# A change to a kernel

A Trainium2 kernel in raw Bass. Each change is traced through the code before it is run; then its result is given, and at the end why.

## The inputs

From the reference program:

~~~python
kernel_name = 'mk_sandwich_d1_jaxref_r4_2a57c9'
_drawn_inputs = setup_inputs
def setup_inputs(seed: int=0):
    np.random.seed(seed)
    _w = jnp.asarray
    def _L0_attn_setup():
        import math
        import jax, jax.numpy as jnp
        import numpy as np
        NUM_HEAD = 16
        BLOCK_SIZE = 512
        def get_slopes(n):
            def pow2(n):
                start = 2 ** (-2 ** (-(math.log2(n) - 3)))
                return [start * start ** i for i in range(n)]
            if math.log2(n).is_integer():
                return pow2(n)
            c = 2 ** math.floor(math.log2(n))
            return pow2(c) + get_slopes(2 * c)[0::2][:n - c]
        key = jax.random.key(seed)
        ks = jax.random.split(key, 5)
        B, T, C = (4, 512, 256)
        x = jax.random.normal(ks[0], (B, T, C), dtype=jnp.float32)
        Wq = 0.02 * jax.random.normal(ks[1], (C, C), dtype=jnp.float32)
        Wk = 0.02 * jax.random.normal(ks[2], (C, C), dtype=jnp.float32)
        Wv = 0.02 * jax.random.normal(ks[3], (C, C), dtype=jnp.float32)
        Wo = 0.02 * jax.random.normal(ks[4], (C, C), dtype=jnp.float32)
        return {'x': x, 'Wq': Wq, 'Wk': Wk, 'Wv': Wv, 'Wo': Wo}
    _L0_attn_in = _L0_attn_setup()
    def _L0_ffn_setup():
        import jax, jax.numpy as jnp
        import numpy as np
        B, S, H, I, E, TOP_K = (1, 512, 256, 512, 8, 2)
        key = jax.random.key(seed)
        ks = jax.random.split(key, 6)
        x = jax.random.normal(ks[0], (B, S, H), dtype=jnp.float32)
        Wr = jax.random.normal(ks[1], (H, E), dtype=jnp.float32) * (1.0 / np.sqrt(H))
        br = jnp.zeros((E,), dtype=jnp.float32)
        W1 = jax.random.normal(ks[2], (E, H, I), dtype=jnp.float32) * (1.0 / np.sqrt(H))
        W3 = jax.random.normal(ks[3], (E, H, I), dtype=jnp.float32) * (1.0 / np.sqrt(H))
        W2 = jax.random.normal(ks[4], (E, I, H), dtype=jnp.float32) * (1.0 / np.sqrt(I))
        return {'x': x, 'Wr': Wr, 'br': br, 'W1': W1, 'W3': W3, 'W2': W2}
    _L0_ffn_in = _L0_ffn_setup()
    _d = {'L0_attn_x': _L0_attn_in['x'], 'L0_attn_Wq': _L0_attn_in['Wq'], 'L0_attn_Wk': _L0_attn_in['Wk'], 'L0_attn_Wv': _L0_attn_in['Wv'], 'L0_attn_Wo': _L0_attn_in['Wo'], 'L0_ffn_Wr': _L0_ffn_in['Wr'], 'L0_ffn_br': _L0_ffn_in['br'], 'L0_ffn_W1': _L0_ffn_in['W1'], 'L0_ffn_W3': _L0_ffn_in['W3'], 'L0_ffn_W2': _L0_ffn_in['W2']}
    _x0 = _d['L0_attn_x']
    _d['L0_attn_x'] = jax.random.normal(jax.random.fold_in(jax.random.key(seed), 1), (1, 4096, 256), dtype=_x0.dtype)
    del _x0
    return _d
def setup_inputs(seed=0):
    import zlib
    import numpy as np
    out = dict(_drawn_inputs(seed))
    spreads = {'L0_ffn_br': (0.0, 0.1)}
    factors = {}
    for name, (base, spread) in spreads.items():
        noise = np.random.default_rng([zlib.crc32(name.encode()), seed]).standard_normal(out[name].shape)
        drawn = base * np.exp(spread * noise) if base else spread * noise
        out[name] = jnp.asarray(drawn.astype(out[name].dtype))
    for name, factor in factors.items():
        out[name] = (out[name] * factor).astype(out[name].dtype)
    return out
~~~

## The kernel

This version passes the check below. Parts that the changes do not touch are left out, as marked.

~~~python
from contextlib import ExitStack
import concourse.bass as bass
from concourse import mybir
ALU = mybir.AluOpType
ACT = mybir.ActivationFunctionType
AX = mybir.AxisListType
F32 = mybir.dt.float32
BF16 = mybir.dt.bfloat16
I32 = mybir.dt.int32
U32 = mybir.dt.uint32
P = 128
T, C = 4096, 256
NH, HD = 16, 16
E, FF, TOPK = 8, 512, 2
KC = C // P
CH = 512
NCH = T // CH
TPC = CH // P
NT = T // P
G, HPG = 4, 4
# ... lines 21 to 25 left out
PROD = len(Q_PARTS) * HD
MAXROW = PROD
ROWS = PROD + 6
# ... lines 29 to 33 left out
def host_constants():
# ... lines 35 to 41 left out
    k_rows = np.ones((G, 6, HPG, T), bf16)
    for n, part in enumerate((high, mid, low)):
        k_rows[:, 3 + n] = part.reshape(G, HPG, T)
    q_rows = np.zeros((6, HPG, CH), bf16)
# ... lines 46 to 65 left out
def project_phase(nc, x, wq, wk, wv, eye, q_parts, k_parts, v_aug):
    with ExitStack() as ctx:
# ... lines 68 to 78 left out
        xnT = kit.sb("p_xnT", [P, KC, CH])
        rest = kit.sb("p_rest", [P, CH])
        parts = [kit.sb(f"p_parts{s}", [P, 4, 3, CH], BF16) for s in range(2)]
        v_st = [kit.sb(f"p_v{s}", [P, TPC, NH, 32]) for s in range(2)]
        xT_ps = kit.ps("p_xT_ps", [P, KC, CH])
        qk_ps = kit.ps("p_qk_ps", [P, 4, CH])
# ... lines 85 to 108 left out
        def _(pool):
# ... lines 110 to 118 left out
            for w, raw in zip(w_sb, w_raw):
                for k in range(KC):
                    last = pool.tensor_copy(w[:, k, :].rearrange("p (g d h) -> p g h d", g=G, d=HD),
                                            raw[:, k, :].rearrange("p (g h d) -> p g h d", g=G, d=HD))
            last.then_inc(weights_ordered, 1)
        @block.sync
        def _(sp):
            for s in range(2):
                sp.dma_start(x_sb[s][:], x[s * CH:(s + 1) * CH, :].rearrange("(j p) c -> p j c", p=P)).then_inc(
                    x_in[s], 16)
            with sp.Fori(0, NCH // 2) as it:
                for s in range(2):
# ... lines 131 to 133 left out
                    nxt = (n + 2) % NCH
                    sp.dma_start(x_sb[s][:], x[bass.ds(nxt * CH, CH), :].rearrange(
                        "(j p) c -> p j c", p=P)).then_inc(x_in[s], 16)
                    for t in range(4):
# ... lines 138 to 140 left out
                        for gg in range(2):
                            dst = store[2 * (t % 2) + gg, 0:PART_ROWS, :, bass.ds(n * CH, CH)].rearrange(
# ... lines 143 to 147 left out
                    sp.dma_start(v_aug[bass.ds(n * CH, CH), :].rearrange("(j p) f -> p j f", p=P),
# ... lines 149 to 154 left out
        def _(dve):
# ... lines 156 to 161 left out
                        last = nc.vector.bn_stats(stats[:, j, :], x_sb[s][:, j, :])
                    last.then_inc(ln, 1)
                    dve.wait_ge(ln, base + 1)
                    pass_wait(dve, passed)
                    for j in range(TPC):
                        last = nc.vector.bn_aggr(mv[:, j, :], stats[:, j, :])
                    last.then_inc(ln, 1)
                    dve.wait_ge(ln, base + 2)
                    nc.vector.tensor_scalar_add(var_eps[:], mv[:, :, 1], EPS).then_inc(var_ready, 1)
                    dve.wait_ge(std_ready, n + 1)
                    nc.vector.reciprocal(rstd[:], std[:]).then_inc(ln, 1)
                    dve.wait_ge(ln, base + 3)
                    dve.wait_ge(transposed, n + ONE)
                    for j in range(TPC):
                        last = nc.vector.tensor_scalar(xn[:, j, :], x_sb[s][:, j, :], mv[:, j, 0:1],
                                                       rstd[:, j:j + 1], ALU.subtract, ALU.mult)
                    last.then_inc(xn_ready, 1)
                    for t in range(4):
                        dve.wait_ge(high_ready, n * 4 + (t + 1))
                        nc.vector.scalar_tensor_tensor(
                            out=rest[:], in0=qk_ps[:, t, :], scalar=SCALE if t < 2 else 1.0,
                            in1=parts[s][:, t, 0, :], op0=ALU.mult, op1=ALU.subtract).then_inc(ln, 1)
                        dve.wait_ge(ln, base + 4 + 2 * t)
                        nc.vector.tensor_copy(parts[s][:, t, 1, :], rest[:]).then_inc(ln, 1)
                        dve.wait_ge(ln, base + 5 + 2 * t)
                        nc.vector.tensor_tensor(parts[s][:, t, 2, :], rest[:], parts[s][:, t, 1, :],
                                                ALU.subtract).then_inc(split_done, 1)
                        dve.wait_ge(split_done, n * 4 + (t + 1) + ONE)
        @block.scalar
        def _(act):
            act.wait_ge(v_ones, 1)
            with act.Fori(0, NCH // 2) as it:
                for s in range(2):
                    n = it * 2 + s
                    act.wait_ge(var_ready, n + 1)
                    nc.scalar.activation(std[:], var_eps[:], ACT.Sqrt).then_inc(std_ready, 1)
                    act.wait_ge(transposed, n + 1 + ONE)
                    act.wait_ge(v_done, n * 2 + ONE)
                    for k in range(KC):
                        last = nc.scalar.activation(xnT[:, k, :], xT_ps[:, k, :], ACT.Copy)
                    last.then_inc(xT_ready, 1)
                    act.wait_ge(qk_stored[s], it * (16 * STORES) + ONE)
                    for t in range(4):
                        act.wait_ge(qk_done, n * 4 + (t + 1))
                        nc.scalar.activation(parts[s][:, t, 0, :], qk_ps[:, t, :], ACT.Copy,
                                             scale=SCALE if t < 2 else 1.0).then_inc(high_ready, 1)
                    act.wait_ge(v_stored[s], it * 16 + ONE)
                    for u in range(2):
                        act.wait_ge(v_done, n * 2 + (u + 1) + ONE)
                        nc.scalar.activation(v_st[s][:, 2 * u:2 * u + 2, :, 0:HD],
                                             v_ps[:, u, :, :].rearrange("p j (h d) -> p j h d", h=NH),
                                             ACT.Copy).then_inc(v_ready, 1)
        @block.tensor
        def _(pe):
            pe.wait_ge(weights_in, 64)
            pe.wait_ge(weights_ordered, 1)
            with pe.Fori(0, NCH) as n:
                pe.wait_ge(xn_ready, n + 1)
                pe.wait_ge(xT_ready, n + ONE)
                for k in range(KC):
                    for j in range(TPC):
                        last = nc.tensor.transpose(xT_ps[:, k, j * P:(j + 1) * P],
                                                   xn[:, j, k * P:(k + 1) * P], ident[:])
                last.then_inc(transposed, 1)
                pe.wait_ge(xT_ready, n + 1 + ONE)
                pe.wait_ge(split_done, n * 4 + ONE)
                for t in range(4):
                    w, m = w_sb[t // 2], t % 2
                    for k in range(KC):
                        last = nc.tensor.matmul(qk_ps[:, t, :], w[:, k, m * P:(m + 1) * P], xnT[:, k, :],
                                                start=(k == 0), stop=(k == KC - 1))
                    last.then_inc(qk_done, 1)
                pe.wait_ge(v_ready, n * 2 + ONE)
                for j in range(TPC):
                    for k in range(KC):
                        last = nc.tensor.matmul(v_ps[:, j // 2, j % 2, :], xnT[:, k, j * P:(j + 1) * P],
                                                w_sb[2][:, k, :], start=(k == 0), stop=(k == KC - 1))
                    if j % 2:
                        last.then_inc(v_done, 1)
def chunk_steps(c):
# ... lines 242 to 265 stand in the diff
        probs = [kit.sb(f"a_p{s}", [P, HPG, CH]) for s in range(SLOTS_P)]
        o_sb = [kit.sb(f"a_o{s}", [P, CH]) for s in range(2)]
        ZEROS = 2048
        zeros = kit.sb("a_zeros", [P, ZEROS])
        ident = kit.sb("a_ident", [P, P], BF16)
        mask_q = kit.sb("a_mask_q", [P, P], BF16)
        mask_k = kit.sb("a_mask_k", [P, P], BF16)
        part_max = kit.sb("a_part_max", [P, TPC * HPG, NCH])
        neg_max = kit.sb("a_neg_max", [P, TPC, HPG])
        max_rest = kit.sb("a_max_rest", [P, TPC, HPG])
        max_cols = kit.sb("a_max_cols", [P, TPC, HPG, 32], BF16)
        st_ps = kit.ps("a_st_ps", [P, SLOTS_ST, CH])
        mx_ps = [kit.ps(f"a_mx_ps{s}", [P, 2, CH]) for s in range(2)]
        ot_ps = kit.ps("a_ot_ps", [P, CH])
        consts_in = kit.sem("a_consts_in")
        cols_zero = kit.sem("a_cols_zero")
        zeros_ready = kit.sem("a_zeros_ready")
        table_zeroed = kit.sem("a_table_zeroed")
        q_in = [kit.sem(f"a_q_in{s}") for s in range(SLOTS_Q)]
        k_in = [kit.sem(f"a_k_in{n}") for n in range(NCH)]
        v_in = [kit.sem(f"a_v_in{n}") for n in range(NCH)]
        scores_ready = kit.sem("a_scores_ready")
        probs_ready = kit.sem("a_probs_ready")
        pv_done = kit.sem("a_pv_done")
        o_copied = kit.sem("a_o_copied")
        o_stored = [kit.sem(f"a_o_stored{s}") for s in range(2)]
        max_ready = kit.sem("a_max_ready")
        max_reduced = kit.sem("a_max_reduced")
        max_step = kit.sem("a_max_step")
        cols_ready = kit.sem("a_cols_ready")
        turned = kit.sem("a_turned")
        rows_written = kit.sem("a_rows_written")
        passed = kit.sem("a_passed")
        from_one = (scores_ready, *o_stored, o_copied)
# ... lines 300 to 305 stand in the diff
            for r, part in enumerate(Q_PARTS):
                eng.dma_start(dst[r * HD:(r + 1) * HD, :, :],
                              q_parts[g, part * HD:(part + 1) * HD, :, tok]).then_inc(done, 16)
            eng.dma_start(dst[PROD:ROWS, :, :], q_rows).then_inc(done, 16)
        def load_k(eng, g, n):
            tok = slice(n * CH, (n + 1) * CH)
            for r0, r1 in ((0, 2 * HD), (2 * HD, PART_ROWS), (PART_ROWS, PROD)):
                eng.dma_start(k_sb[r0:r1, :, tok], k_parts[g, 0:r1 - r0, :, tok]).then_inc(k_in[n], 16)
            eng.dma_start(k_sb[PROD:ROWS, :, tok], k_rows[g, :, :, tok]).then_inc(k_in[n], 16)
            eng.dma_start(v_sb[:, n * TPC:(n + 1) * TPC, :],
                          v_aug[tok, :].rearrange("(b p) (g f) -> g p b f", p=P, g=G)[g]).then_inc(v_in[n], 16)
        @block.gpsimd
        def _(pool):
            start_at_one(pool, from_one)
            pool.dma_start(ident[:], masks[0]).then_inc(consts_in, 16)
            pool.dma_start(mask_q[:], masks[1]).then_inc(consts_in, 16)
            pool.dma_start(mask_k[:], masks[2]).then_inc(consts_in, 16)
            pool.memset(max_cols[:], 0.0).then_inc(cols_zero, 1)
            pool.memset(zeros[:], 0.0).then_inc(zeros_ready, 1)
            pool.wait_ge(zeros_ready, 1)
            flat = table.rearrange("(p r) c -> p (r c)", p=P)
            for f in range(0, flat.shape[1], ZEROS):
                pool.dma_start(flat[:, f:f + ZEROS], zeros[:]).then_inc(table_zeroed, 16)
            for dst, src in weight_loads:
                pool.dma_start(dst, src).then_inc(weights_in, 16)
            pool.wait_ge(table_zeroed, 16 * (TABLE * C // ZEROS))
        @block.sync
        def _(sp):
            def store_o(g, c):
# ... lines 335 to 351 stand in the diff
                    last_step = STEP0[NCH - 1] + TPC * (n + 1)
                    sp.wait_ge(scores_ready, g * UNITS + last_step * HPG + ONE)
                    pass_wait(sp, passed)
                    sp.wait_ge(pv_done, g * STEPS + last_step)
                    pass_wait(sp, passed)
                    load_k(sp, nxt, n)
                store_o(g, NCH - 1)
# ... lines 359 to 376 stand in the diff
                for hh in range(2):
                    h = 2 * hp + hh
                    last = nc.tensor.matmul(mx_ps[slot][:, hh, 0:width], q_sb[c % SLOTS_Q][0:ROWS, h, j * P:(j + 1) * P],
                                            k_sb[0:ROWS, h, kc * CH:kc * CH + width], start=True, stop=not diagonal)
                    if diagonal:
                        last = nc.tensor.matmul(mx_ps[slot][:, hh, width - P:width], ident[:], mask_q[:],
                                                start=False, stop=True)
                last.then_inc(max_ready, 1)
            def turn(slot):
                for j in range(TPC):
                    last = nc.tensor.matmul(mx_ps[slot][:, 0, j * P:(j + 1) * P],
# ... lines 388 to 407 stand in the diff
                    s = STEP0[c] + b
                    if b == 0:
                        pe.wait_ge(o_copied, g * NCH + c + ONE)
                    if b >= n and c == b // TPC and b % TPC == 0:
                        pe.wait_ge(v_in[c], (g + 1) * 16)
                    pe.wait_ge(probs_ready, g * UNITS + (s + 1) * HPG)
                    for h in range(HPG):
                        last = nc.tensor.matmul(ot_ps[32 * h:32 * h + 32, q0:CH], v_sb[:, b, 32 * h:32 * h + 32],
                                                probs[s % SLOTS_P][:, h, q0:CH], start=(b == 0),
                                                stop=(b == n + TPC - 1))
# ... lines 418 to 427 stand in the diff
                        u = STEP0[c] * HPG + i
                        j = b - TPC * c
# ... lines 430 to 438 stand in the diff
                        last.then_inc(scores_ready, 1)
                        if h == 2 and pending is not None:
# ... lines 441 to 483 stand in the diff
                        q0 = max(0, b - TPC * c) * P
                        act.wait_ge(scores_ready, g * UNITS + (s * HPG + h + 1) + ONE)
                        if h == 0 and s >= SLOTS_P:
                            act.wait_ge(pv_done, g * STEPS + (s - SLOTS_P + 1))
                        nc.scalar.activation(probs[s % SLOTS_P][:, h, q0:CH], st_ps[:, (s * HPG + h) % SLOTS_ST, q0:CH],
# ... lines 489 to 512 stand in the diff
                nc.vector.tensor_copy(max_cols[:, :, :, 0], neg_max[:]).then_inc(max_step, 1)
                dve.wait_ge(max_step, step + 2)
                nc.vector.tensor_tensor(max_rest[:], neg_max[:], max_cols[:, :, :, 0], ALU.subtract).then_inc(
                    max_step, 1)
                dve.wait_ge(max_step, step + 3)
                nc.vector.tensor_copy(max_cols[:, :, :, 1], max_rest[:]).then_inc(max_step, 1)
                dve.wait_ge(max_step, step + 4)
# ... lines 520 to 537 stand in the diff
    def link(self, instruction):
        self.count += 1
        instruction.then_inc(self.sem, 1)
        self.eng.wait_ge(self.sem, self.base + self.count)
def combine_phase(nc, x, wo, wr, br, eye, o_dram, x1, xn2, top_val, top_idx):
    with ExitStack() as ctx:
        kit = Kit(nc, ctx)
        ident = kit.sb("c_ident", [P, P])
        wo_sb = kit.sb("c_wo", [P, KC, C])
        wr_sb = kit.sb("c_wr", [P, KC, E])
        br_sb = kit.sb("c_br", [P, E])
        o_in_sb = [kit.sb(f"c_o{s}", [P, G, CH]) for s in range(2)]
        x_sb = [kit.sb(f"c_x_in{s}_sb", [P, TPC, C]) for s in range(2)]
        recip = kit.sb("c_recip", [P, TPC, NH])
        o_norm = kit.sb("c_o_norm", [P, TPC, C])
        o_nT = kit.sb("c_o_nT", [P, TPC, KC * P])
        y = kit.sb("c_y", [P, TPC, C])
        x1_c = kit.sb("c_x1_chunk", [P, TPC, C])
        x2_c = kit.sb("c_x2_chunk", [P, TPC, C])
        x2T = kit.sb("c_x2T", [P, TPC, KC * P])
        logits = kit.sb("c_logits", [P, TPC, E])
        top8 = kit.sb("c_top8", [P, TPC, E])
        idx8 = kit.sb("c_idx8", [P, TPC, E], U32)
        stats = kit.sb("c_stats", [P, TPC, 6])
        mv = kit.sb("c_mv", [P, TPC, 2])
        rstd = kit.sb("c_rstd", [P, TPC])
        var_eps = [kit.sb(f"c_var_eps{s}", [P, TPC]) for s in range(2)]
        std = [kit.sb(f"c_std{s}", [P, TPC]) for s in range(2)]
        o_ps = [kit.ps(f"c_o_ps{s}", [P, NH, 32]) for s in range(2)]
        tr_ps = [kit.ps(f"c_tr_ps{s}", [P, 2, KC * P]) for s in range(2)]
        att_ps = kit.ps("c_att_ps", [P, TPC, C])
        log_ps = kit.ps("c_log_ps", [P, TPC, E])
        weights_in = kit.sem("c_weights_in")
        o_in = [kit.sem(f"c_o_in{s}") for s in range(2)]
        x_in = [kit.sem(f"c_x_in{s}") for s in range(2)]
        kept = kit.sem("c_kept")
        o_turned = kit.sem("c_o_turned")
        o_divided = kit.sem("c_o_divided")
        on_turned = kit.sem("c_on_turned")
        on_copied = kit.sem("c_on_copied")
        att_done = kit.sem("c_att_done")
        att_read = kit.sem("c_att_read")
        ln_var = kit.sem("c_ln_var")
        ln_std = kit.sem("c_ln_std")
        x2_ready = kit.sem("c_x2_ready")
        x2_turned = kit.sem("c_x2_turned")
        x2_copied = kit.sem("c_x2_copied")
        logits_done = kit.sem("c_logits_done")
        logits_read = kit.sem("c_logits_read")
        div_step = kit.sem("c_div_step")
        res_step = kit.sem("c_res_step")
        ln_step = kit.sem("c_ln_step")
        top_step = kit.sem("c_top_step")
        passed = kit.sem("c_passed")
        from_one = (logits_read, logits_done, kept, x2_turned)
        block = ctx.enter_context(nc.Block())
        KEEP = 2 * 16
        def chunk(n):
            return bass.ds(n * CH, CH)
        def tiles(n):
            return bass.ds(n * TPC, TPC)
        def skewed(eng, first, second, residual=None):
            def step(n, s):
                if residual is not None:
                    residual(n - 1, 1 - s)
                first(n, s)
                second(n - 1, 1 - s)
            first(0, 0)
            with eng.Fori(0, NCH // 2 - 1) as it:
                step(it * 2 + 1, 1)
                step(it * 2 + 2, 0)
            step(NCH - 1, 1)
            if residual is not None:
                residual(NCH - 1, 1)
            second(NCH - 1, 1)
        @block.sync
        def _(sp):
            sp.dma_start(ident[:], eye).then_inc(weights_in, 16)
            sp.dma_start(wo_sb[:], wo.rearrange("(k p) n -> p k n", p=P)).then_inc(weights_in, 16)
            sp.dma_start(wr_sb[:], wr.rearrange("(k p) n -> p k n", p=P)).then_inc(weights_in, 16)
            sp.dma_start(br_sb[:], br.partition_broadcast(P)).then_inc(weights_in, 16)
            def load(n, s):
                sp.dma_start(o_in_sb[s][:], o_dram[:, :, chunk(n)].rearrange("g r t -> r g t")).then_inc(o_in[s], 16)
                sp.dma_start(x_sb[s][:], x[chunk(n), :].rearrange("(j p) c -> p j c", p=P)).then_inc(x_in[s], 16)
            def keep(n):
                sp.wait_ge(x2_ready, n + 1)
                pass_wait(sp, passed)
                sp.dma_start(x1[chunk(n), :].rearrange("(j p) c -> p j c", p=P), x1_c[:]).then_inc(kept, 16)
# ... lines 626 to 639 left out
        def _(pool):
            start_at_one(pool, from_one)
        @block.tensor
        def _(pe):
            pe.wait_ge(weights_in, 64)
            def first(n, s):
                pe.wait_ge(o_in[s], (n + (2 - s)) * 8)
                for j in range(TPC):
# ... lines 648 to 651 left out
                    for g in range(G):
# ... lines 653 to 686 left out
            skewed(pe, first, second)
        @block.scalar
        def _(act):
# ... lines 690 to 692 left out
            def first(n, s):
# ... lines 694 to 703 left out
            skewed(act, first, second, residual=lambda n, s: std_of(0, n * 2))
        @block.vector
        def _(dve):
# ... lines 707 to 724 left out
            def first(n, s):
# ... lines 726 to 760 left out
            skewed(dve, first, second, residual)
ROUTE_TILES = (TOPK * T + E * (P - 1)) // P
TABLE = 72
assert TABLE == ROUTE_TILES + ROUTE_TILES % 2
def route_phase(nc, tri, tile_starts, xn2, top_val, top_idx, place, weight, tile_expert, xs_dram):
    with ExitStack() as ctx:
# ... lines 767 to 799 left out
        def _(sp):
# ... lines 801 to 803 left out
        def _(act):
# ... lines 805 to 807 left out
        def _(pe):
# ... lines 809 to 815 left out
        def _(pool):
# ... lines 817 to 820 left out
            for k in range(TOPK):
                for t in range(NT):
                    pool.indirect_dma_start(out=xs_dram, out_offset=bass.IndirectOffsetOnAxis(
                        ap=place[:, k, t:t + 1], axis=0), in_=xn2[:, t, :], in_offset=None).then_inc(scattered, 16)
            pool.wait_ge(scattered, TOPK * NT * 16)
        @block.vector
        def _(dve):
# ... lines 828 to 856 left out
            for k in range(TOPK):
                st.link(nc.vector.tensor_tensor(picked[:], pos[:], chosen[k][:], ALU.mult))
                st.link(nc.vector.tensor_reduce(place_f[:, k, :], picked[:], AX.X, ALU.add))
            nc.vector.tensor_copy(place[:], place_f[:]).then_inc(places_ready, 1)
            st.link(nc.vector.tensor_tensor(below[:], ends[:].unsqueeze(1).broadcast_to([P, TABLE, E]),
                                            starts_sb[:].unsqueeze(2).broadcast_to([P, TABLE, E]), ALU.is_le))
            st.link(nc.vector.tensor_reduce(tile_e[:], below[:], AX.X, ALU.add))
            st.link(nc.vector.tensor_scalar_min(tile_e[:], tile_e[:], float(E - 1)))
            st.link(nc.vector.tensor_copy(tile_expert[:], tile_e[:]))
def experts_phase(nc, eye, w1_sb, w3_sb, w2_sb, weights_in, weights_count, tile_expert, xs_dram, ys_dram):
    with ExitStack() as ctx:
# ... lines 868 to 900 left out
        def _(sp):
# ... lines 902 to 924 left out
        def _(pool):
            start_at_one(pool, from_one)
        @block.tensor
        def _(pe):
# ... lines 929 to 936 left out
            def gate_up(n, s, after):
                e = pe.value_load(tile_expert[0:1, bass.ds(n, 1)], min_val=0, max_val=E - 1)
                pe.wait_ge(xT_copied, n + 1)
                if after:
# ... lines 941 to 945 left out
                if after:
# ... lines 947 to 989 left out
        def _(act):
# ... lines 991 to 1008 left out
        def _(dve):
            def copy_xT(n, s, after):
                dve.wait_ge(x_turned, n + 1)
                if after:
# ... lines 1013 to 1041 left out
def gather_phase(nc, x1, place, weight, ys_dram, out):
    with ExitStack() as ctx:
        kit = Kit(nc, ctx)
        SLOTS = 4
        rows_sb = [[kit.sb(f"g_rows{s}_{k}", [P, TPC, C]) for k in range(TOPK)] for s in range(SLOTS)]
# ... lines 1047 to 1067 left out
        def _(pool):
            for n in range(NCH):
                if n >= SLOTS:
                    pool.wait_ge(mixed_done, n - SLOTS + 1)
                for j in range(TPC):
                    for k in range(TOPK):
                        t = n * TPC + j
                        pool.indirect_dma_start(out=rows_sb[n % SLOTS][k][:, j, :], out_offset=None, in_=ys_dram,
                                                in_offset=bass.IndirectOffsetOnAxis(ap=place[:, k, t:t + 1], axis=0)
                                                ).then_inc(rows_in[n % SLOTS], 16)
        @block.vector
        def _(dve):
# ... lines 1080 to 1113 left out
        def _(act):
# ... lines 1115 to 1118 left out
        def _(sp):
            def load_x1(n):
                sp.dma_start(x1_sb[n % SLOTS][:], x1[n * CH:(n + 1) * CH, :].rearrange(
# ... lines 1122 to 1124 left out
            for n in range(NCH):
# ... lines 1126 to 1128 left out
                sp.dma_start(out[n * CH:(n + 1) * CH, :].rearrange("(j p) c -> p j c", p=P),
# ... lines 1130 to 1132 left out
def block_program(nc, x, wq, wk, wv, wo, wr, br, w1, w3, w2, eye, tri, tile_starts, q_rows, k_rows, masks, out):
    x = x.rearrange("b t c -> (b t) c")
    out = out.rearrange("b t c -> (b t) c")
    q_parts = nc.dram_tensor("q_parts", [G, PART_ROWS, HPG, T], BF16).ap()
    k_parts = nc.dram_tensor("k_parts", [G, PART_ROWS, HPG, T], BF16).ap()
    v_aug = nc.dram_tensor("v_aug", [T, NH * 32], F32).ap()
    o_dram = nc.dram_tensor("o_heads", [G, P, T], F32).ap()
# ... lines 1140 to 1143 left out
    with ExitStack() as ctx:
# ... lines 1145 to 1153 left out
        place = kit.sb("place", [P, TOPK, NT], U32)
        weight = kit.sb("weight", [P, TOPK, NT])
        tile_expert = kit.sb("tile_expert", [P, TABLE], I32)
        with ExitStack() as routing:
# ... lines 1158 to 1162 left out
            route_phase(nc, tri, tile_starts, xn2, top_val, top_idx, place, weight, tile_expert, xs_dram)
        experts_phase(nc, eye, w1_sb, w3_sb, w2_sb, weights_in, 16 * len(loads), tile_expert, xs_dram, ys_dram)
        gather_phase(nc, x1, place, weight, ys_dram, out)
# ... lines 1166 to 1168 left out
def kernel(**inputs):
# ... lines 1170 to 1175 left out
    for name in INPUTS + CONSTANTS:
        a = np.ascontiguousarray(inputs[name] if name in inputs else constants[name])
        arrays[name] = a
        args.append(nc.dram_tensor(name, a.shape, mybir.dt.from_np(a.dtype), kind="ExternalInput").ap())
# ... lines 1180 to 1183 left out
~~~

## The check

Each version is built for the chip and then run in the instruction-level simulator with its race detector on. The run must end, and the outputs must be finite and agree with the reference within bounds. A version can fail by a data race, a semaphore race, a deadlock, NaN or inf, wrong values, a read of memory that it has not written, or a refusal by the build. The simulator fills memory that was never written with NaN and refuses most reads of bytes that still belong to an earlier tile.

## Change 1, to the kernel above

~~~diff
--- before.py
+++ after.py
@@ -242,24 +242,45 @@
     return TPC * (c + 1)
 STEPS = sum(chunk_steps(c) for c in range(NCH))
 UNITS = STEPS * HPG
-MAX_UNITS = sum(TPC * 2 * (c + 1) for c in range(NCH))
-STEP0 = [sum(chunk_steps(d) for d in range(c)) for c in range(NCH)]
-MAX_TAIL = 10
+STEP0 = [sum(chunk_steps(d) for d in range(c)) for c in range(NCH + 1)]
+LEAD = 3
+RELOAD = 12
+TAIL = 10
 def max_units(c):
     return [(kc, j, hp) for kc in range(c + 1) for j in range(TPC) for hp in range(2)]
-def stage_plan(c):
-    units = max_units((c + 1) % NCH)
-    total = HPG * chunk_steps(c)
-    end = total - MAX_TAIL
-    begin = total // 2 if c == NCH - 1 else 0
+def max_unit0(c):
+    return c // NCH * MAX_UNITS + sum(len(max_units(d)) for d in range(c % NCH))
+MAX_UNITS = sum(len(max_units(c)) for c in range(NCH))
+def group_plan():
+    deadlines = [(STEP0[c] * HPG - TAIL, max_unit0(c + 1)) for c in range(LEAD, NCH)]
+    deadlines.append((UNITS - TAIL, max_unit0(NCH + LEAD)))
+    at, done = 0, max_unit0(LEAD)
     after = {}
-    for i, unit in enumerate(units):
-        after.setdefault(begin + i * (end - begin) // len(units), []).append(unit)
-    return after, end + 5
+    place = {}
+    while deadlines:
+        knot = max(deadlines, key=lambda d: (d[1] - done) / (d[0] - at))
+        for m in range(done, knot[1]):
+            place[m] = at + (m - done) * (knot[0] - at) // (knot[1] - done)
+        deadlines = [d for d in deadlines if d[0] > knot[0]]
+        at, done = knot
+    u = 0
+    for c in range(LEAD, NCH + LEAD):
+        for i in range(len(max_units(c % NCH))):
+            u = max(u, place[max_unit0(c) + i])
+            if c >= NCH:
+                u = max(u, (STEP0[NCH - 1] + TPC * (c - NCH + 1)) * HPG + RELOAD)
+            after.setdefault(u, []).append(("unit", c, i))
+        after.setdefault(min(u + 5, UNITS - 1), []).append(("turn", c))
+        u = min(u + 1, UNITS - 1)
+    return after
 def attention_phase(nc, q_parts, k_parts, v_aug, q_rows, k_rows, masks, o_dram, table, weight_loads, weights_in):
     with ExitStack() as ctx:
         kit = Kit(nc, ctx)
-        SLOTS_Q, SLOTS_ST, SLOTS_P = 4, 3, 3
+        SLOTS_Q, SLOTS_ST, SLOTS_P = LEAD + 1, 3, 3
+        assert NCH % SLOTS_Q == 0
+        PLAN = group_plan()
+        EVENTS = MAX_UNITS + NCH
+        assert EVENTS % 2 == 0 and STEPS % SLOTS_P == 0 and UNITS % SLOTS_ST == 0
         k_sb = kit.sb("a_k", [P, HPG, T], BF16)
         v_sb = kit.sb("a_v", [P, NT, HPG * 32])
         q_sb = [kit.sb(f"a_q{s}", [P, HPG, CH], BF16) for s in range(SLOTS_Q)]
@@ -300,6 +321,8 @@
         block = ctx.enter_context(nc.Block())
         Q_LOAD, K_LOAD = 7 * 16, 4 * 16
         MAX_STEPS = 4
+        def event(c, i):
+            return max_unit0(c) + c + i
         def load_q(eng, g, c):
             dst, tok = q_sb[c % SLOTS_Q], slice(c * CH, (c + 1) * CH)
             done = q_in[c % SLOTS_Q]
@@ -335,17 +358,17 @@
                 sp.wait_ge(o_copied, g * NCH + (c + 1) + ONE)
                 pass_wait(sp, passed)
                 sp.dma_start(o_dram[g, :, c * CH:(c + 1) * CH], o_sb[c % 2][:]).then_inc(o_stored[c % 2], 16)
-            load_q(sp, 0, 0)
-            load_k(sp, 0, 0)
-            load_q(sp, 0, 1)
-            for n in range(1, NCH):
+            for c in range(LEAD):
+                load_q(sp, 0, c)
+                load_k(sp, 0, c)
+            for n in range(LEAD, NCH):
                 load_k(sp, 0, n)
             with sp.Fori(0, G) as g:
                 nxt = (g + 1) % G
                 for c in range(NCH):
                     sp.wait_ge(scores_ready, g * UNITS + STEP0[c] * HPG + ONE)
                     pass_wait(sp, passed)
-                    load_q(sp, g if c + 2 < NCH else nxt, (c + 2) % NCH)
+                    load_q(sp, g if c + LEAD < NCH else nxt, (c + LEAD) % NCH)
                     if c > 0:
                         store_o(g, c - 1)
                 for n in range(NCH):
@@ -359,18 +382,20 @@
             for s in range(2):
                 sp.wait_ge(o_stored[s], 16 * G * NCH // 2 + ONE)
             for s in range(SLOTS_Q):
-                sp.wait_ge(q_in[s], Q_LOAD * (G * NCH // SLOTS_Q + (1 if s < 2 else 0)))
+                sp.wait_ge(q_in[s], Q_LOAD * (G * NCH // SLOTS_Q + (1 if s < LEAD else 0)))
             for n in range(NCH):
                 sp.wait_ge(k_in[n], K_LOAD * (G + 1))
                 sp.wait_ge(v_in[n], 16 * (G + 1))
         @block.tensor
         def _(pe):
             pe.wait_ge(consts_in, 48)
-            def wait_max_slot(unit_before, turn_before):
-                if unit_before is not None:
-                    pe.wait_ge(max_reduced, unit_before + 1)
-                if turn_before is not None:
-                    pe.wait_ge(rows_written, (turn_before + 1) * HPG)
+            def wait_slot(g, c, i):
+                if i >= 2:
+                    pe.wait_ge(max_reduced, g * MAX_UNITS + (max_unit0(c) + i - 1))
+                elif i == 1 and c > 0:
+                    pe.wait_ge(rows_written, (g * NCH + c) * HPG)
+                elif i == 0 and c > 0:
+                    pe.wait_ge(max_reduced, g * MAX_UNITS + max_unit0(c))
             def max_unit(slot, c, kc, j, hp):
                 diagonal = kc == c
                 width = (j + 1) * P if diagonal else CH
@@ -388,20 +413,25 @@
                                             max_cols[:, j, :, :].rearrange("p h e -> p (h e)"), ident[:],
                                             start=True, stop=True)
                 last.then_inc(turned, 1)
-            pe.wait_ge(q_in[0], Q_LOAD)
-            pe.wait_ge(k_in[0], K_LOAD)
-            for i, (kc, j, hp) in enumerate(max_units(0)):
-                wait_max_slot(i - 2 if i >= 2 else None, None)
-                max_unit(i % 2, 0, kc, j, hp)
-            n0 = len(max_units(0))
-            wait_max_slot(n0 - 2, None)
-            pe.wait_ge(cols_ready, 1)
-            turn(n0 % 2)
+            def max_event(g, what, c, i=None):
+                units = max_units(c % NCH)
+                if what == "unit":
+                    kc, j, hp = units[i]
+                    if i == 0:
+                        pe.wait_ge(q_in[c % SLOTS_Q], (g * (NCH // SLOTS_Q) + (c // SLOTS_Q + 1)) * Q_LOAD)
+                    if kc == c % NCH and j == 0 and hp == 0:
+                        pe.wait_ge(k_in[kc], (g + (c // NCH + 1)) * K_LOAD)
+                    wait_slot(g, c, i)
+                    max_unit(event(c, i) % 2, c, kc, j, hp)
+                else:
+                    wait_slot(g, c, len(units))
+                    pe.wait_ge(cols_ready, g * NCH + (c + 1))
+                    turn(event(c, len(units)) % 2)
+            for c in range(LEAD):
+                for i in range(len(max_units(c))):
+                    max_event(0, "unit", c, i)
+                max_event(0, "turn", c)
             with pe.Fori(0, G) as g:
-                ring = n0 + 1
-                before = [("unit", g * MAX_UNITS + (n0 - 1)), ("turn", g * NCH)]
-                unit_no = g * MAX_UNITS + n0
-                units_here = 0
                 def pv(c, b):
                     n = TPC * c
                     q0 = max(0, b - n) * P
@@ -418,10 +448,6 @@
                     last.then_inc(pv_done, 1)
                 pending = None
                 for c in range(NCH):
-                    after, turn_at = stage_plan(c)
-                    cn = (c + 1) % NCH
-                    gn = g + (c + 1) // NCH
-                    first = True
                     pe.wait_ge(rows_written, (g * NCH + (c + 1)) * HPG)
                     for i in range(HPG * chunk_steps(c)):
                         b, h = divmod(i, HPG)
@@ -430,9 +456,8 @@
                         q0 = max(0, j) * P
                         if u >= SLOTS_ST:
                             pe.wait_ge(probs_ready, g * UNITS + (u - SLOTS_ST + 1))
-                        q_c = q_sb[c % SLOTS_Q]
                         last = nc.tensor.matmul(st_ps[:, u % SLOTS_ST, q0:CH], k_sb[0:ROWS, h, b * P:(b + 1) * P],
-                                                q_c[0:ROWS, h, q0:CH], start=True, stop=(j < 0))
+                                                q_sb[c % SLOTS_Q][0:ROWS, h, q0:CH], start=True, stop=(j < 0))
                         if j >= 0:
                             last = nc.tensor.matmul(st_ps[:, u % SLOTS_ST, q0:q0 + P], ident[:], mask_k[:],
                                                     start=False, stop=True)
@@ -441,43 +466,25 @@
                             pv(*pending)
                         if h == 3:
                             pending = (c, b)
-                        for kc, tile, hp in after.get(i, ()):
-                            if first:
-                                pe.wait_ge(q_in[cn % SLOTS_Q], (gn * 2 + (cn // SLOTS_Q + 1)) * Q_LOAD)
-                                first = False
-                            if kc == cn and tile == 0 and hp == 0:
-                                pe.wait_ge(k_in[kc], (gn + 1) * K_LOAD)
-                            wait_max_slot(before[0][1] if before[0][0] == "unit" else None,
-                                          before[0][1] if before[0][0] == "turn" else None)
-                            max_unit(ring % 2, cn, kc, tile, hp)
-                            before = [before[1], ("unit", unit_no + units_here)]
-                            units_here += 1
-                            ring += 1
-                        if i == turn_at:
-                            wait_max_slot(before[0][1] if before[0][0] == "unit" else None,
-                                          before[0][1] if before[0][0] == "turn" else None)
-                            pe.wait_ge(cols_ready, g * NCH + (c + 2))
-                            turn(ring % 2)
-                            before = [before[1], ("turn", g * NCH + (c + 1))]
-                            ring += 1
+                        for what in PLAN.get(u, ()):
+                            max_event(g, *what)
                 pv(*pending)
         @block.scalar
         def _(act):
-            def write_rows(slot, c, n):
-                act.wait_ge(turned, n + 1)
+            def write_rows(g, c):
+                slot = event(c, len(max_units(c % NCH))) % 2
+                act.wait_ge(turned, g * NCH + (c + 1))
                 for h in range(HPG):
                     nc.scalar.activation(q_sb[c % SLOTS_Q][MAXROW:MAXROW + 3, h, :],
                                          mx_ps[slot][32 * h:32 * h + 3, 0, :], ACT.Copy).then_inc(rows_written, 1)
-            n0 = len(max_units(0))
-            write_rows(n0 % 2, 0, 0)
+            for c in range(LEAD):
+                write_rows(0, c)
             with act.Fori(0, G) as g:
-                ring = n0 + 1
                 def copy_out(c):
                     act.wait_ge(pv_done, g * STEPS + (STEP0[c] + chunk_steps(c)))
                     act.wait_ge(o_stored[c % 2], (g * (NCH // 2) + c // 2) * 16 + ONE)
                     nc.scalar.activation(o_sb[c % 2][:], ot_ps[:], ACT.Copy).then_inc(o_copied, 1)
                 for c in range(NCH):
-                    after, turn_at = stage_plan(c)
                     for i in range(HPG * chunk_steps(c)):
                         b, h = divmod(i, HPG)
                         s = STEP0[c] + b
@@ -489,24 +496,24 @@
                                              ACT.Exp).then_inc(probs_ready, 1)
                         if c > 0 and i == 4:
                             copy_out(c - 1)
-                        ring += len(after.get(i, ()))
-                        if i == turn_at:
-                            write_rows(ring % 2, (c + 1) % NCH, g * NCH + (c + 1))
-                            ring += 1
+                        for what, chunk, *_ in PLAN.get(s * HPG + h, ()):
+                            if what == "turn":
+                                write_rows(g, chunk)
                 copy_out(NCH - 1)
         @block.vector
         def _(dve):
-            def reduce_units(ring, c, first_unit):
-                for i, (kc, j, hp) in enumerate(max_units(c)):
-                    width = (j + 1) * P if kc == c else CH
-                    dve.wait_ge(max_ready, first_unit + (i + 1))
+            def reduce_units(g, c):
+                for i, (kc, j, hp) in enumerate(max_units(c % NCH)):
+                    width = (j + 1) * P if kc == c % NCH else CH
+                    dve.wait_ge(max_ready, g * MAX_UNITS + (max_unit0(c) + i + 1))
                     nc.vector.tensor_reduce(part_max[:, HPG * j + 2 * hp:HPG * j + 2 * hp + 2, kc],
-                                            mx_ps[(ring + i) % 2][:, :, 0:width], AX.X,
+                                            mx_ps[event(c, i) % 2][:, :, 0:width], AX.X,
                                             ALU.max).then_inc(max_reduced, 1)
-            def split_max(c, units_done, turn_no):
+            def split_max(g, c):
+                turn_no = g * NCH + c
                 step = turn_no * MAX_STEPS
-                dve.wait_ge(max_reduced, units_done)
-                nc.vector.tensor_reduce(neg_max[:].rearrange("p j h -> p (j h)"), part_max[:, :, 0:c + 1], AX.X,
+                dve.wait_ge(max_reduced, g * MAX_UNITS + max_unit0(c + 1))
+                nc.vector.tensor_reduce(neg_max[:].rearrange("p j h -> p (j h)"), part_max[:, :, 0:c % NCH + 1], AX.X,
                                         ALU.max, negate=True).then_inc(max_step, 1)
                 dve.wait_ge(turned, turn_no)
                 dve.wait_ge(max_step, step + 1)
@@ -520,18 +527,13 @@
                 nc.vector.tensor_tensor(max_cols[:, :, :, 2], max_rest[:], max_cols[:, :, :, 1],
                                         ALU.subtract).then_inc(cols_ready, 1)
             dve.wait_ge(cols_zero, 1)
-            n0 = len(max_units(0))
-            reduce_units(0, 0, 0)
-            split_max(0, n0, 0)
+            for c in range(LEAD):
+                reduce_units(0, c)
+                split_max(0, c)
             with dve.Fori(0, G) as g:
-                ring = n0 + 1
-                done = n0
-                for c in range(NCH):
-                    cn = (c + 1) % NCH
-                    reduce_units(ring, cn, g * MAX_UNITS + done)
-                    done += len(max_units(cn))
-                    ring += len(max_units(cn)) + 1
-                    split_max(cn, g * MAX_UNITS + done, g * NCH + (c + 1))
+                for c in range(LEAD, NCH + LEAD):
+                    reduce_units(g, c)
+                    split_max(g, c)
 class Steps:
     def __init__(self, eng, sem, base):
         self.eng, self.sem, self.base, self.count = eng, sem, base, 0
~~~

### Trace

1. The diff, hunk by hunk.
 - Planning constants: `STEP0` gains a ninth entry. `stage_plan` is replaced by `group_plan`, with `LEAD = 3`, `RELOAD = 12`, `TAIL = 10`, and `max_unit0` is new.
 - `SLOTS_Q = LEAD + 1` = 4, as before; `PLAN`, `EVENTS` and asserts are new.
 - `event(c, i)` is the new slot number for `mx_ps`.
 - sync: three q and k loads come first, then q loads run `LEAD` ahead into `q_sb[c % 4]`, counted on `q_in`. The final wait count changes.
 - tensor: `wait_slot` replaces `wait_max_slot`; `max_event` takes units and turns from `PLAN`; the prologue covers chunks 0 to 2. Semaphores: `max_reduced`, `rows_written`, `cols_ready`, `q_in`, `k_in`.
 - scalar: `write_rows(g, c)` follows `PLAN` turns. vector: `reduce_units` and `split_max` run over chunks 3 to 10.

2. Constants. `chunk_steps(c)` = 4(c+1), so `STEP0` = 0, 4, 12, 24, 40, 60, 84, 112, 144; STEPS = 144, UNITS = 576. `len(max_units(c))` = 8(c+1), so `max_unit0` for 0..8 = 0, 8, 24, 48, 80, 120, 168, 224, 288, then 296, 312, 336 for 9, 10, 11. MAX_UNITS = 288. EVENTS = 296 is even, 144 % 3 = 0 and 576 % 3 = 0, so the asserts hold. `max_unit0` names MAX_UNITS in its body, but it is called only after that name is set.

3. Sync loads. Trip g = 0, c = 0 loads chunk 3 into slot 3, which is unused. Trip c = 1 waits for 16 scores (with ONE) and loads chunk 4 into slot 0; chunk 0's scores and max units have been issued on the tensor queue before that count, and matmuls complete in order there. Trip c = 5 loads `nxt` chunk 0 into slot 0 after chunk 4's scores. The number of q loads per slot is 2 per group (8 over 4 groups) plus one for slots 0, 1, 2, which matches `1 if s < LEAD else 0`. For chunk 4, `q_in[0]` must reach 2 * Q_LOAD; for chunk 8 in group 0, 3 * Q_LOAD. Both match.

4. Tensor prologue. Is the two-slot ring of `mx_ps` right when turns follow their units? Chunk 0 has events 0..7 and the turn is event 8, slot 0. `wait_slot(0, 0, 8)` asks `max_reduced` >= 7, which frees event 6. Unit (1,0) is event 9, slot 1, and waits for `max_reduced` >= 8, freeing event 7. Unit (1,1) is event 10, slot 0, shared with turn 0 at event 8, and waits `rows_written` >= 4. Turn 0 is already issued, scalar runs `write_rows(0, 0)`, and vector has run `split_max(0, 0)`, so the wait is met. Unit (1,2) waits for 8 + 2 - 1 = 9 reductions, freeing event 9. Chunk 2 goes the same way with `rows_written` >= 8. The prologue ends with 48 units, three turns and `rows_written` reaching 12.

5. The scheme needs turn c-1 to be issued before unit (c,1). Does `group_plan` keep that order inside the loop? Deadlines are (86, 80), (150, 120), (230, 168), (326, 224), (438, 288), (566, 336), starting from at = 0, done = 48. Slopes: 32/86 = 0.372, 72/150 = 0.480, 120/230 = 0.522, 176/326 = 0.540, 240/438 = 0.548, 288/566 = 0.509. The greatest is (438, 288), so for m = 48..287 `place[m] = (m - 48) * 438 // 240`, about 1.8 score units per max unit.

6. Chunk 3 has m = 48..79. `place[79]` = 31 * 438 // 240 = 13578 // 240 = 56, so u = 56 after its last unit. `after.setdefault(min(u + 5, UNITS - 1), []).append(("turn", c))` puts turn 3 at 61. Then `u = min(u + 1, UNITS - 1)` gives 57. Only one step is added before the next chunk, not five.

7. Chunk 4: `place[80]` = 32 * 438 // 240 = 14016 // 240 = 58, so unit (4,0) sits at 58. `place[81]` = 33 * 438 // 240 = 14454 // 240 = 60, so unit (4,1) sits at 60, ahead of turn 3 at 61.

8. Run the tensor queue. At u = 58, `wait_slot(0, 4, 0)` asks `max_reduced` >= 80. All of chunk 3's units are issued and vector reduces them without needing the turn, so this passes; event 84 writes slot 0. At u = 60 the call is `wait_slot(0, 4, 1)`, taking `elif i == 1 and c > 0: pe.wait_ge(rows_written, (g * NCH + c) * HPG)`, which is `rows_written` >= 16.

9. Who could raise `rows_written` from 12 to 16? Only `write_rows`, four increments per call, after `act.wait_ge(turned, g * NCH + (c + 1))`. For chunk 3 that is `turned` >= 4. `turned` is incremented only by `turn(...)` on tensor, which stands at u = 61 in the same stream, behind the blocked wait. `rows_written` is not in `from_one = (scores_ready, *o_stored, o_copied)`, and the wait carries no ONE, so no starting offset helps. The wait can never be met.

10. Could another queue escape the cycle? Scalar's turn handling at 61 comes after the exp of u = 61, which needs `scores_ready` for a score matmul that tensor has not reached. Vector can finish `split_max(0, 3)`, since its `turned` >= 3 holds, then reduces unit 80 and waits for `max_ready` >= 82, with tensor stopped before unit 81. Sync's next load waits for `scores_ready` of stage 3 at 96 score units; only scores 0..60 were issued. All are stuck behind tensor.

11. Is score u = 60 itself reachable? It lies in stage 2 (48..95). Stages 0, 1 and 2 wait for `rows_written` >= 4, 8, 12, all given by the prologue. `probs_ready` waits follow the exps three units back. Output slots: stage 1 needs `o_copied` for chunk 0, and `copy_out(0)` runs at i = 4 of stage 1; stage 2 needs `copy_out(1)` at i = 4 of stage 2, that is u = 52. The pending `pv` of the new chunk comes only at i = 6, u = 54, so those score units do not block it. The point at 60 is reached.

12. Are there earlier faults of another kind? The slot for turn 3 is event 83, slot 1, and unit (4,0) is event 84, slot 0, whose former user is unit (3,31), event 82, reduced under `max_reduced` >= 80. `split_max` rewrites `max_cols` only after `dve.wait_ge(turned, turn_no)`. `part_max` is rewritten by chunk 4's reductions after `split_max(0, 3)`'s reading reduce; `max_step` waits in `split_max` put that read before them. No data race is seen before u = 60.

13. Weighing. The tensor queue waits at u = 60 for rows that depend on its own turn at u = 61; this is fixed by arithmetic and occurs on every schedule, in group 0. The forecast is a deadlock in the attention phase.

Verdict before the run: it deadlocks (chance of passing: 3 in 100).

### Result

The version deadlocked.

~~~text
DeadlockException: Deadlock detected!
simulate(): machine quiescent with 11 timeline(s) still parked — deadlock:
  Core 0: PE waits for ACT, ACT waits for PE.
  The program has branches, so an instruction said to be still to come may never run.
  Core 0: PE is stuck at I-1969 (Matmult, kernel.py:404): a_rows_written (Sem157) is 12 and must be >= 16. ACT I-6560 (Activation, kernel.py:478) would add 1, but comes 2 instructions after I-6554, where ACT is stuck; 31 more instructions would add to it.
  Core 0: ACT is stuck at I-6554 (Activation, kernel.py:495): a_scores_ready (Sem146) is 62 and must be >= 63. PE I-1411 (Matmult, kernel.py:462) adds 1 on each pass of its loop, and PE is stuck in that loop at I-1969; 575 more instructions would add to it.
  Core 0: PL is stuck at I-10586 (EventSemaphore, just after kernel.py:353): barrier_Pool_Activation_PE_DVE_SP_gather (Sem96) is 0 and must be >= 4. PE I-10579 (Drain) would add 1, but comes 2539 instructions after I-1969, where PE is stuck; 19 more instructions would add to it.
  Core 0: DVE is stuck at I-9392 (TensorReduce, kernel.py:509)
~~~

## Trying a fix

Step 9 of the trace found this, from the placement in steps 6 and 7: `a_rows_written` stays at 12 below 16 because turn 3 stands at 61, behind unit (4,1) at 60. ACT's 62 below 63 is the exp of score 61. `group_plan` has to place each turn before the next chunk.

~~~diff
--- before.py
+++ after.py
@@ -272,5 +272,5 @@
             after.setdefault(u, []).append(("unit", c, i))
         after.setdefault(min(u + 5, UNITS - 1), []).append(("turn", c))
-        u = min(u + 1, UNITS - 1)
+        u = min(u + 5, UNITS - 1)
     return after
 def attention_phase(nc, q_parts, k_parts, v_aug, q_rows, k_rows, masks, o_dram, table, weight_loads, weights_in):
~~~

The next chunk's first unit can now share the turn's step but is appended after it, and ACT writes the rows after an exp whose score is already issued. Recounted turns stand at 61, 134, 222, 324, 441, 481, 504 and 568, before their stages and the group's end. Delays are absorbed by `max(u, place[...])`. Slots and totals are unchanged. The remaining risk is a race in the deeper q ring that the deadlock hid. Chance of passing: 89 in 100.

The patched version passed the check.

The run confirms the patched order and shows no race; it was not run on a chip. The patch cures the fault, and it moves the start of a next chunk back by at most three score units, for example unit (4,0) from 58 to 61. "Before the next chunk" is stricter than needed: the slot wait of unit (c+1, 0) is only on `max_reduced`. "Deeper q ring" is false: `SLOTS_Q` is 4 before and after; the loads run further ahead.

## Why change 1 failed

The rule comes from the code: a queue must not wait for a result that depends on an instruction that stands later in the same queue. `wait_slot` takes turn c-1 as issued before unit (c, 1), but does not establish it. Before the change `stage_plan` put the turn at `end + 5`, inside its stage, and the next chunk's units began in the next one; `before` recorded the events as issued. A chip would hang too: the Trainium skill's page on debugging hangs names unsatisfiable semaphore waits as a cause.

The trace in hindsight. The forecast of a deadlock was right. Steps 6 and 7 decided it by the placement, and steps 8 to 10 closed the cycle. The message also settles step 11, that u = 60 is reached. The vector stop in step 10, at a reduction waiting for `max_ready` >= 82, agrees with DVE stuck at a TensorReduce, though the message prints no semaphore value for it. The patched version passed, so step 12's finding of no data race before u = 60 stands, and the rest of the change brought no fault that the check finds.

To carry over. When a plan interleaves two kinds of event on one queue and they share slots, list the planned positions around each boundary and check that every slot wait names an event already issued earlier in that queue.
